# A change to a kernel

A Trainium2 kernel in raw Bass. Each change is traced through the code before it is run; then its result is given, and at the end why.

## The inputs

From the reference program:

~~~python
kernel_name = 'mk_flamingo_gated_d1_seqx_r4_53f67a'
~~~

The reference program's inputs, by name, type and shape:

~~~text
x: float32 [4, 512, 512]
itok_BxS_13_99985: int32 [4, 512]
ctx_2048: float32 [4, 512, 512]
g_xattn: float32 [1]
g_ffn: float32 [1]
L0_ffn_Wr: float32 [512, 8]
L0_ffn_br: float32 [8]
L0_ffn_Wd: float32 [8, 512, 16]
L0_ffn_bd: float32 [8, 16]
L0_ffn_Wu: float32 [8, 16, 512]
L0_ffn_bu: float32 [8, 512]
~~~

## The kernel

This version passes the check below. Parts that the changes do not touch are left out, as marked.

~~~python
import numpy as np
import concourse.bass as bass
from concourse import mybir
from contextlib import ExitStack
def kernel_body(
    nc: bass.Bass,
    x: bass.AP,
    tok: bass.AP,
    ctx_w: bass.AP,
    g_xattn: bass.AP,
    g_ffn: bass.AP,
    Wr: bass.AP,
    br: bass.AP,
    Wd: bass.AP,
    bd: bass.AP,
    Wu: bass.AP,
    bu: bass.AP,
    out: bass.AP,
):
    fp32, fp16 = mybir.dt.float32, mybir.dt.float16
    i32, u32 = mybir.dt.int32, mybir.dt.uint32
    ALU = mybir.AluOpType
    ACT = mybir.ActivationFunctionType
    AX = mybir.AxisListType
    P = 128
    B, S, D = x.shape
    N = B * S
    E = ctx_w.shape[0]
    KC = D // P
    C = N // P
    T = N // P
    NP = T + E - 1
    LATE = E - 1
    VOCAB = 25000
    PER_EXPERT = VOCAB // E
    EF, _, R = Wd.shape
    ER = EF * R
    HC = ER + EF
    BONUS = 3.0 * (1.0 - min(1 / 1250, 1.0))
    EPS = 1e-5
    WK = 10
    PK = 15
    SB = 127 + 63 + WK
    ONE_EXP = float(1 << 23)
# ... lines 45 to 47 left out
    with ctx:
        def sb(name, shape, dt=fp32):
            return ctx.enter_context(nc.sbuf_tensor(name, shape, dt))
        def pb(name, shape, dt=fp32):
            return ctx.enter_context(nc.psum_tensor(name, shape, dt))
        def sem(name):
            return ctx.enter_context(nc.semaphore(name))
        ident = sb("ident", [P, P])
        before = sb("before", [P, P])
        ones = sb("ones", [P, P])
        slot_no = sb("slot_no", [P, P])
# ... lines 59 to 130 left out
        Q = 32
# ... lines 132 to 144 left out
        out_coef = sb("out_coef", [P, 1])
        xs = sb("xs", [P, 2 * T, D])
        x1 = xs[:, T:2 * T, :]
        st1 = sb("st1", [P, 6])
        mv1 = sb("mv1", [P, 2])
        st2 = sb("st2", [P, 6])
        mv2 = sb("mv2", [P, 2])
        ve = sb("ve", [P, 2, T])
        rs = sb("rs", [P, 2, T])
# ... lines 154 to 164 left out
        h2T_lo = sb("h2T_lo", [P, KC, P], fp16)
        hid = sb("hid", [P, HC])
        top8 = sb("top8", [P, 8])
        arg8 = sb("arg8", [P, 8], u32)
        arg8f = sb("arg8f", [P, 8])
        gate_cell = sb("gate_cell", [P, 5])
        gap = sb("gap", [P, 1])
        half_tanh = sb("half_tanh", [P, 1])
        half_first = sb("half_first", [P, EF])
        half_second = sb("half_second", [P, EF])
        half_sum = sb("half_sum", [P, EF])
        half_dif = sb("half_dif", [P, EF])
        w8 = sb("w8", [P, EF])
        weighted = sb("weighted", [P, ER])
        w_rep = sb("w_rep", [P, 3, Q])
        wtT_hi = sb("wtT_hi", [P, P], fp16)
# ... lines 181 to 188 left out
        ps_wT = pb("ps_wT", [P, KC, P])
        ps_o = pb("ps_o", [P, D])
        s_tok = sem("s_tok")
        s_wload = [sem(f"s_wload{e}") for e in range(E)]
# ... lines 193 to 238 left out
        stats2 = sem("stats2")
        aggr2 = sem("aggr2")
        rstd2 = sem("rstd2")
        rs_step = sem("rs_step")
        normed2 = sem("normed2")
# ... lines 244 to 246 left out
        hid_mm = sem("hid_mm")
        hid_done = sem("hid_done")
        top_done = sem("top_done")
        arg_done = sem("arg_done")
        argf_done = sem("argf_done")
        gap_done = sem("gap_done")
        tanh_done = sem("tanh_done")
        halves_done = sem("halves_done")
        mix_done = sem("mix_done")
        w8_done = sem("w8_done")
        weighted_done = sem("weighted_done")
        wtT_done = sem("wtT_done")
        wtT_hi_done = sem("wtT_hi_done")
        wtT_lo_done = sem("wtT_lo_done")
        o_mm = sem("o_mm")
        out_done = sem("out_done")
        block = ctx.enter_context(nc.Block())
        def some(n, off, i):
            return 0 <= i + off < n
        def pipeline(eng, step, first, pairs, tiles):
            def work(i):
                return ([(some(NP, off, i), i + off == 0) for off in pairs]
                        + [(some(T, off, i), i + off == 0) for off in tiles])
            end = max(NP - min(pairs), T - min(tiles))
            while first < end:
                last = first + 1
                while last < end and work(last) == work(first):
                    last += 1
                if last == first + 1:
                    step(first, first)
                else:
                    odd = (last - first) % 2
                    if odd:
                        step(first, first)
                    with eng.Fori(0, (last - first) // 2) as n:
                        step(n * 2 + (first + odd), first)
                        step(n * 2 + (first + odd + 1), first)
                first = last
        def col(k):
            return bass.ds(k, 1)
        def flat(row):
            return row.rearrange("p o d -> p (o d)")
        def wait_last(eng, done, k):
            if not (isinstance(k, int) and k == 0):
                eng.wait_ge(done, k)
        AHEAD = 4
        w_banks = [[ps_pT, ps_y, ps_wT, ps_o], [ps_h2T, ps_pT, ps_y, ps_wT],
                   [ps_y, ps_h2T, ps_wT, ps_o], [ps_h2T, ps_wT, ps_o, ps_hid]]
        def w_bank(e, kc):
            bank = w_banks[e][kc]
            return bank[:, :, :].rearrange("p c q -> p (c q)") if len(bank.shape) == 3 else bank[:, :]
        def last_in_bank(e, kc):
            before_it = [n + 1 for n in range(e * KC + kc)
                         if w_banks[n // KC][n % KC] is w_banks[e][kc]]
            return before_it[-1] if before_it else 0
        @block.sync
        def _(sp):
            sp.dma_start(tok_i[:, :], tok.rearrange("b (q c) -> (b q) c", c=C)).then_inc(s_tok, 16)
            def load_weights(e):
                sp.dma_start(w_nat[:, e, :, :], ctx_w[e, :, :].rearrange("(c p) k -> p c k", p=P))\
                  .then_inc(s_wload[e], 16)
            load_weights(0)
            load_weights(1)
            load_weights(2)
            for t in range(T):
                sp.wait_ge(s_gather[t], 16)
                sp.sem_inc(x_in, 1)
                if t == 0:
                    sp.dma_start(gates_in[:, 0:1], g_xattn.rearrange("(a n) -> a n", a=1).to_broadcast([P, 1])).then_inc(s_gates_in, 16)
                    sp.dma_start(gates_in[:, 1:2], g_ffn.rearrange("(a n) -> a n", a=1).to_broadcast([P, 1])).then_inc(s_gates_in, 16)
                    load_weights(3)
                    sp.dma_start(b_in[:, 0:ER], bd.rearrange("(a e) r -> a (e r)", a=1).to_broadcast([P, ER])).then_inc(s_small, 16)
                    sp.dma_start(b_in[:, ER:HC], br.rearrange("(a e) -> a e", a=1).to_broadcast([P, EF])).then_inc(s_small, 16)
                    sp.dma_start(wr_nat[:, :, :], Wr.rearrange("(p c) e -> p c e", c=KC)).then_inc(s_small, 16)
                    sp.dma_start(wd_nat[:, :, :, :], Wd.rearrange("e (p c) r -> p e (c r)", c=KC)).then_inc(s_small, 16)
                    sp.dma_start(wu_nat[:, :], Wu.rearrange("e r d -> (e r) d")).then_inc(s_small, 16)
                    sp.wait_ge(s_const, 2)
                    for n in range(3):
                        sp.dma_start(bu_nat[n * Q:n * Q + EF, :], bu[:, :]).then_inc(s_small, 16)
            sp.wait_ge(s_scatter, 16 * T)
        @block.gpsimd
        def _(pool):
            g = nc.gpsimd
            g.memset(neg_half[:, :], -0.5).then_inc(s_pool, 1)
            g.memset(before[:, :], 1.0).then_inc(s_pool, 1)
            g.memset(ident[:, :], 0.0).then_inc(s_pool, 1)
            g.memset(ones[:, :], 1.0)
            pool.wait_ge(s_pool, 3)
            g.affine_select(out=ident[:, :], in_=ident[:, :], compare_op=ALU.not_equal, fill=1.0,
                            base=0, pattern=[[-1, P]], channel_multiplier=1)
            g.affine_select(out=before[:, :], in_=before[:, :], compare_op=ALU.is_gt, fill=0.0,
                            base=0, pattern=[[1, P]], channel_multiplier=-1)
            g.iota(row_id1[:, :], pattern=[[1, C]], base=1, channel_multiplier=C,
                   allow_small_or_imprecise_dtypes=True)
            g.iota(pair_no[:, :], pattern=[[1, NP]], base=0, channel_multiplier=0,
                   allow_small_or_imprecise_dtypes=True)
            g.iota(slot_no[:, :], pattern=[[1, P]], base=0, channel_multiplier=0,
                   allow_small_or_imprecise_dtypes=True).then_inc(s_const, 1)
            g.memset(bu_nat[:, :], 0.0)
            g.memset(w_rep[:, :, :], 0.0)
            g.memset(sq_parts[:, :], 0.0).then_inc(s_const, 1)
            pool.wait_ge(s_gather_rows, 1)
            def gather(t):
                if t < T:
                    g.indirect_dma_start(
                        out=xs[:, t, :], out_offset=None, in_=x_rows[:, :],
                        in_offset=bass.IndirectOffsetOnAxis(ap=rows_of[:, t:t + 1], axis=0),
                    ).then_inc(s_gather[t], 16)
            for t in range(AHEAD):
                gather(t)
            steps = [0]
            def then(ins):
                steps[0] += 1
                ins.then_inc(rs_step, 1)
                pool.wait_ge(rs_step, steps[0])
            def rstd(n, mv, k, done):
                then(g.tensor_scalar(ve[:, n, k:k + 1], mv[:, 1:2], EPS, None, ALU.add))
                then(g.tensor_tensor(rs[:, n, k:k + 1], ve[:, n, k:k + 1], neg_half[:, :], ALU.pow))
                g.tensor_scalar(mrs[:, n, k:k + 1], mv[:, 0:1], -1.0, rs[:, n, k:k + 1],
                                ALU.mult, ALU.mult).then_inc(done, 1)
            for i in range(-3, T + LATE + 3):
                if some(T, 3, i):
                    pool.wait_ge(aggr1, i + 4)
                    rstd(0, mv1, i + 3, rstd1)
                gather(i + 3 + AHEAD)
                k = i - 1 - LATE
                if 0 <= k < T:
                    pool.wait_ge(aggr2, k + 1)
                    rstd(1, mv2, k, rstd2)
                k = i - 3 - LATE
                if 0 <= k < T:
                    pool.wait_ge(out_done, k + 1)
                    g.indirect_dma_start(
                        out=out_rows[:, :],
                        out_offset=bass.IndirectOffsetOnAxis(ap=rows_of[:, k:k + 1], axis=0),
                        in_=x1[:, k, :], in_offset=None,
                    ).then_inc(s_scatter, 16)
        @block.tensor
        def _(pe):
            mm, tr = nc.tensor.matmul, nc.tensor.transpose
            def w_blocks(e, blocks=range(KC)):
                pe.wait_ge(s_wload[e], 16)
                for kc in blocks:
                    if last_in_bank(e, kc):
                        pe.wait_ge(s_wlo, last_in_bank(e, kc))
                    for c in range(KC):
                        last = tr(w_bank(e, kc)[:, c * P:(c + 1) * P],
                                  w_nat[:, e, c, kc * P:(kc + 1) * P], ident[:, :])
                    last.then_inc(s_wT, 1)
            def top_norms_T(e):
                pe.wait_ge(s_partsq, e + 1)
                if e:
                    pe.wait_ge(s_scale, e)
                tr(ps_hid[0:1, 0:P], part_sq[:, e:e + 1], ident[:, :]).then_inc(s_sqT, 1)
            def top_norm(e):
                pe.wait_ge(s_topsq, e + 1)
                mm(ps_hid[:, P:P + 1], ones[0:1, :], top_sq[:, e:e + 1],
                   start=True, stop=True).then_inc(s_topall, 1)
            pe.wait_ge(s_const, 1)
            pe.wait_ge(s_counts, 1)
            mm(ps_hid[:, 0:E], before[:, :], per_row[:, :], start=True, stop=True)
            mm(ps_hid[:, E:2 * E], ones[:, :], per_row[:, :], start=True, stop=True).then_inc(s_rows_mm, 1)
            w_blocks(0)
            pe.wait_ge(s_hot, 1)
            for c in range(C):
                last = mm(ps_hT[:, 0, 0:T], hot_slot[:, c, :], hot_tile[:, c, :],
                          start=(c == 0), stop=(c == C - 1))
            last.then_inc(s_rows_mm, 1)
# ... lines 415 to 424 left out
            def split_product(ps, lhs_hi, lhs_lo, e):
                for kc in range(KC):
                    hi = w_hi[:, bass.ds(e, 1), kc, :].rearrange("p e n -> p (e n)")
                    lo = w_lo[:, bass.ds(e, 1), kc, :].rearrange("p e n -> p (e n)")
                    mm(ps[:, :], lhs_hi[:, kc, :], hi, start=(kc == 0), stop=False)
                    mm(ps[:, :], lhs_hi[:, kc, :], lo, start=False, stop=False)
                    last = mm(ps[:, :], lhs_lo[:, kc, :], hi, start=False, stop=(kc == KC - 1))
                return last
            def expert_of(k):
                return pe.value_load(expert_i[0:1, col(k)], min_val=0, max_val=E - 1)
            def step(i, i0):
                e_last = expert_of(i - 1) if some(NP, -1, i0) else None
                e_now = expert_of(i) if some(NP, 0, i0) else None
                if some(T, -3 - LATE, i0):
                    k = i - 3 - LATE
                    pe.wait_ge(h2T_lo_done, k + 1)
                    wait_last(pe, hid_done, k)
                    for c in range(KC):
                        mm(ps_hid[:, 0:HC], h2T_hi[:, c, :], w_in_hi[:, c, :], start=(c == 0), stop=False)
                        mm(ps_hid[:, 0:HC], h2T_hi[:, c, :], w_in_lo[:, c, :], start=False, stop=False)
                        last = mm(ps_hid[:, 0:HC], h2T_lo[:, c, :], w_in_hi[:, c, :],
                                  start=False, stop=(c == KC - 1))
                    last.then_inc(hid_mm, 1)
                if some(T, -4 - LATE, i0):
                    k = i - 4 - LATE
                    pe.wait_ge(wtT_lo_done, k + 1)
                    wait_last(pe, out_done, k)
                    mm(ps_o[:, :], wtT_hi[:, :], wu_hi[:, :], start=True, stop=False)
                    mm(ps_o[:, :], wtT_hi[:, :], wu_lo[:, :], start=False, stop=False)
                    mm(ps_o[:, :], wtT_lo[:, :], wu_hi[:, :], start=False, stop=False)
                    mm(ps_o[:, :], gwT[:, :], bu3[:, :], start=False, stop=True).then_inc(o_mm, 1)
                if some(NP, -1, i0):
                    k = i - 1
                    pe.wait_ge(prod_done, k + 1)
                    for c in range(KC):
                        last = tr(ps_pT[:, c, :], prod[:, c * P:(c + 1) * P], ident[:, :])
                    last.then_inc(pT_done, 1)
                if some(NP, 0, i0):
                    k = i
                    if isinstance(i, int) and i < E:
                        pe.wait_ge(s_wlo, (i + 1) * KC)
                    pe.wait_ge(hT_lo_done, k + 1)
                    split_product(ps_a, hT_hi, hT_lo, e_now).then_inc(a_done, 1)
                if some(NP, 1, i0):
                    k = i + 1
                    pe.wait_ge(normed1, k + 1)
                    for c in range(KC):
                        last = tr(ps_hT[:, c, :], h[:, c * P:(c + 1) * P], ident[:, :])
                    last.then_inc(hT_done, 1)
                if some(T, -2 - LATE, i0):
                    k = i - 2 - LATE
                    pe.wait_ge(normed2, k + 1)
                    for c in range(KC):
                        last = tr(ps_h2T[:, c, :], h2[:, c, :], ident[:, :])
                    last.then_inc(h2T_done, 1)
                if some(T, -3 - LATE, i0):
                    k = i - 3 - LATE
                    pe.wait_ge(weighted_done, k + 1)
                    wait_last(pe, wtT_lo_done, k)
                    tr(ps_wT[:, 0, :], weighted[:, :], ident[:, :])
                    tr(ps_wT[0:Q3, 1, :], w_rep[:, :, :].rearrange("p a q -> p (a q)"),
                       ident[:, :]).then_inc(wtT_done, 1)
                if some(NP, -1, i0):
                    k = i - 1
                    pe.wait_ge(pT_lo_done, k + 1)
                    wait_last(pe, x1_done, k)
                    if isinstance(k, int) and k == 0:
                        pe.wait_ge(s_wlo, 2 * KC + 1)
                    split_product(ps_y, pT_hi, pT_lo, e_last).then_inc(y_done, 1)
            step(-1, -1)
            top_norms_T(2)
            w_blocks(1, range(1, KC))
            top_norm(2)
            pe.wait_ge(s_expert, 1)
            step(0, 0)
            w_blocks(2)
            step(1, 1)
            top_norms_T(3)
            w_blocks(3, range(0, KC - 1))
            top_norm(3)
            pe.wait_ge(s_scale, E)
            w_blocks(3, range(KC - 1, KC))
            step(2, 2)
            step(3, 3)
            pe.wait_ge(s_ffn_part, 1)
            mm(ps_hid[:, 0:2], ones[:, :], ffn_parts[:, :], start=True, stop=True).then_inc(s_ffn_tot, 1)
            step(4, 4)
            step(5, 5)
            pe.wait_ge(s_ffn_w, 1)
            pipeline(pe, step, 6, (-1, 0, 1), (-2 - LATE, -3 - LATE, -4 - LATE))
        @block.scalar
        def _(act):
            a = nc.scalar.activation
            def square_sums(e, blocks=range(KC)):
                act.wait_ge(s_wload[e], 16)
                for c in blocks:
                    act.wait_ge(s_sq, 1 + e * KC + c)
                    a(sq_act[:, :], w_nat[:, e, c, :], ACT.Square,
                      accum_out=row_sq[:, e, c:c + 1]).then_inc(s_sq, 1)
            def high_parts(e):
                act.wait_ge(s_scale, e + 1)
                for kc in range(KC):
                    act.wait_ge(s_wT, e * KC + kc + 1)
                    a(w_hi[:, e, kc, :], w_bank(e, kc), ACT.Copy, scale=s_w[:, e:e + 1]).then_inc(s_whi, 1)
            def ffn_squares():
                act.wait_ge(s_small, 16 * 8)
                act.wait_ge(s_sq, 1 + E * KC)
                parts = [(wd_nat[:, :, :, :], sq_act[:, :].rearrange("p (e c r) -> p e c r", c=KC, r=R), P),
                         (wr_nat[:, :, :], sq_act[:, 0:KC * EF].rearrange("p (c e) -> p c e", e=EF), P),
                         (b_in[0:1, :], sq_act[0:1, 0:HC], 1),
                         (wu_nat[:, :], sq_act[:, :], ER),
                         (bu_nat[0:EF, :], sq_act[0:EF, :], EF)]
                act.wait_ge(s_ffn_scale, 1)
                for n, (src, dst, rows) in enumerate(parts):
# ... lines 539 to 541 left out
            def ffn_high_parts():
                act.wait_ge(s_ffn_scale, 2)
                a(w_in_hi[:, :, 0:ER].rearrange("p c (e r) -> p e c r", r=R), wd_nat[:, :, :, :],
                  ACT.Copy, scale=s_ffn[:, 0:1])
                a(w_in_hi[:, :, ER:HC], wr_nat[:, :, :], ACT.Copy, scale=s_ffn[:, 0:1])
                a(wu_hi[:, :], wu_nat[:, :], ACT.Copy, scale=s_ffn[:, 1:2])
                a(bu3[:, :], bu_nat[:, :], ACT.Copy, scale=s_ffn[0:Q3, 1:2]).then_inc(s_ffn_hi, 1)
            def step(i, i0):
                if some(NP, -1, i0):
                    k = i - 1
                    act.wait_ge(pT_done, k + 1)
                    wait_last(act, y_done, k)
                    a(pT_hi[:, :, :], ps_pT[:, :, :], ACT.Copy).then_inc(pT_hi_done, 1)
                if some(T, -3 - LATE, i0):
                    k = i - 3 - LATE
                    act.wait_ge(gap_done, k + 1)
                    a(half_tanh[:, :], gap[:, :], ACT.Tanh, scale=half_inv[:, :]).then_inc(tanh_done, 1)
                if some(T, -2 - LATE, i0):
                    k = i - 2 - LATE
                    act.wait_ge(rstd2, k + 1)
                    wait_last(act, h2T_done, k)
                    a(h2[:, :, :], x1[:, col(k), :].rearrange("p o (q c) -> p c (o q)", c=KC),
                      ACT.Identity, bias=mrs[:, 1, col(k)], scale=rs[:, 1, col(k)]).then_inc(normed2, 1)
                if some(NP, 0, i0):
                    k = i
                    act.wait_ge(a_done, k + 1)
                    a(silu[:, :], ps_a[:, :], ACT.Silu, scale=inv_t[:, col(k)]).then_inc(silu_done, 1)
                if some(NP, 1, i0):
                    k = i + 1
                    act.wait_ge(hT_done, k + 1)
                    wait_last(act, a_done, k)
                    a(hT_hi[:, :, :], ps_hT[:, :, :], ACT.Copy).then_inc(hT_hi_done, 1)
                if some(T, -2 - LATE, i0):
                    k = i - 2 - LATE
                    act.wait_ge(h2T_done, k + 1)
                    wait_last(act, hid_mm, k)
                    a(h2T_hi[:, :, :], ps_h2T[:, :, :], ACT.Copy).then_inc(h2T_hi_done, 1)
                if some(T, -3 - LATE, i0):
                    k = i - 3 - LATE
                    act.wait_ge(wtT_done, k + 1)
                    wait_last(act, o_mm, k)
                    a(wtT_hi[:, :], ps_wT[:, 0, :], ACT.Copy)
                    a(gwT[:, :], ps_wT[0:Q3, 1, :], ACT.Copy).then_inc(wtT_hi_done, 1)
                if some(NP, 2, i0):
                    k = i + 2
                    tile = (0 if isinstance(k, int) and k == 0 else
                            act.value_load(pair_tile_i[0:1, col(k)], min_val=0, max_val=T - 1))
                    act.wait_ge(rstd1, k + 1 if some(T, 2, i0) else T)
                    wait_last(act, hT_done, k)
                    a(h[:, :], flat(xs[:, col(tile), :]), ACT.Identity,
                      bias=mrs[:, 0, col(tile)], scale=rs[:, 0, col(tile)]).then_inc(normed1, 1)
            act.wait_ge(s_pool, 1)
            a(sq_act[0:1, 0:1], neg_half[0:1, :], ACT.Silu).then_inc(s_sq, 1)
# ... lines 595 to 620 left out
        def _(dve):
            v = nc.vector
            steps = [0]
            def then(ins):
                steps[0] += 1
                ins.then_inc(s_route, 1)
                dve.wait_ge(s_route, steps[0])
# ... lines 628 to 634 left out
            then(last)
            then(v.tensor_tensor(member[:, :, :], ge[:, 0:E, :], ge[:, 1:E + 1, :], ALU.subtract))
            v.reduce_sum(per_row[:, :], member[:, :, :], axis=AX.X).then_inc(s_counts, 1)
            then(v.tensor_tensor_scan(run[:, :], member[:, :, :].rearrange("p e c -> p (e c)"),
                                      zeros[:, :], 0.0, ALU.add, ALU.add))
            then(v.tensor_copy(prev_end[:, 1:E],
                               run[:, :].rearrange("p (e c) -> p e c", c=C)[:, 0:E - 1, C - 1]))
            then(v.reduce_sum(token_e[:, :], ge[:, 1:E, :].rearrange("p e c -> p c e"), axis=AX.X))
            dve.wait_ge(s_const, 1)
            v.tensor_copy(slot_no16[:, :], slot_no[:, :])
            dve.wait_ge(s_rows_mm, 1)
            totals = ps_hid[:, E:2 * E]
            then(v.scalar_tensor_tensor(shift[:, :], ps_hid[:, 0:E], -1.0, prev_end[:, :],
                                        ALU.add, ALU.subtract))
            then(v.tensor_tensor(shift[:, :], shift[:, :], totals, ALU.subtract))
            then(v.tensor_tensor_scan(end_slot[:, :], totals, zeros[:, 0:E], 0.0, ALU.add, ALU.add))
            v.tensor_copy(start_i[:, :], end_slot[:, 0:E - 1])
            then(v.tensor_tensor(shift[:, :], shift[:, :], end_slot[:, :], ALU.add))
            v.tensor_scalar(start_i[:, :], start_i[:, :], 7, None, ALU.logical_shift_right)
            then(v.tensor_tensor(cand[:, :, :], run[:, :].rearrange("p (e c) -> p e c", c=C),
                                 shift[:, :].unsqueeze(2).to_broadcast([P, E, C]), ALU.add))
            v.tensor_copy(start_f[:, :], start_i[:, :])
            then(v.tensor_tensor(cand[:, :, :], cand[:, :, :], member[:, :, :], ALU.mult))
            v.tensor_tensor(first_pair[:, :], start_f[:, :], pair_no[:, 1:E], ALU.add)
            then(v.reduce_sum(slot1[:, :], cand[:, :, :].rearrange("p e c -> p c e"), axis=AX.X))
            then(v.tensor_copy(slot_i[:, :], slot1[:, :]))
# ... lines 661 to 664 left out
            v.tensor_tensor(hot_slot[:, :, :], in_tile_f[:, :].unsqueeze(2).to_broadcast([P, C, P]),
                            slot_no16[:, :].unsqueeze(1).to_broadcast([P, C, P]), ALU.is_equal)
            then(v.tensor_tensor(is_tile[:, :, :], tile_f[:, :].unsqueeze(2).to_broadcast([P, C, T]),
                                 pair_no[:, 0:T].unsqueeze(1).to_broadcast([P, C, T]), ALU.is_equal))
            v.tensor_tensor(hot_tile[:, :, :], is_tile[:, :, :],
                            row_id1[:, :].unsqueeze(2).to_broadcast([P, C, T]),
                            ALU.mult).then_inc(s_hot, 1)
            then(v.tensor_tensor(pair_f[:, :], tile_f[:, :], token_e[:, :], ALU.add))
            def top_rows(e):
                dve.wait_ge(s_sq, 1 + (e + 1) * KC)
                v.reduce_max(part_sq[:, e:e + 1], row_sq[:, e, :], axis=AX.X).then_inc(s_partsq, 1)
            def top_row(e):
                dve.wait_ge(s_sqT, e + 1)
                v.reduce_max(top_sq[:, e:e + 1], ps_hid[0:1, 0:P], axis=AX.X).then_inc(s_topsq, 1)
            def scale(e):
                dve.wait_ge(s_topall, e + 1)
                then(v.tensor_copy(top_all[:, e:e + 1], ps_hid[:, P:P + 1]))
                then(v.tensor_scalar(half_exp[:, e:e + 1], top_all[:, e:e + 1].bitcast(i32), 24, None,
                                     ALU.logical_shift_right))
                v.tensor_scalar(scale_w[:, e:e + 1], half_exp[:, e:e + 1], -ONE_EXP, SB * ONE_EXP,
                                ALU.mult, ALU.add).then_inc(s_scale, 1)
            def low_parts(e, blocks=range(KC)):
                for kc in blocks:
                    dve.wait_ge(s_whi, e * KC + kc + 1)
                    v.scalar_tensor_tensor(w_lo[:, e, kc, :], w_bank(e, kc), s_w[:, e:e + 1],
                                           w_hi[:, e, kc, :],
                                           ALU.mult, ALU.subtract).then_inc(s_wlo, 1)
            def row_numbers():
                dve.wait_ge(s_rows_mm, 2)
                v.tensor_scalar(rows_of[:, :], ps_hT[:, 0, 0:T], -1.0, None, ALU.add)\
                 .then_inc(s_gather_rows, 1)
            def hot_pairs():
                v.tensor_tensor(hot_pair[:, :, :], pair_f[:, :].unsqueeze(2).to_broadcast([P, C, NP]),
                                pair_no[:, :].unsqueeze(1).to_broadcast([P, C, NP]),
                                ALU.is_equal).then_inc(s_hot_pair, 1)
            def pairs_experts():
                for e in range(E - 1):
                    last = v.tensor_scalar(past[:, e, :], pair_no[:, :], first_pair[:, e:e + 1], None, ALU.is_ge)
                then(last)
                then(v.reduce_sum(expert_f[:, :], past[:, :, :].rearrange("p e t -> p t e"), axis=AX.X))
            def pairs_tiles():
                then(v.tensor_tensor(pair_tile[:, :], pair_no[:, :], expert_f[:, :], ALU.subtract))
                then(v.tensor_scalar(pair_tile[:, :], pair_tile[:, :], float(T - 1), None, ALU.min))
                v.tensor_copy(pair_tile_i[:, :], pair_tile[:, :])
                v.memset(again[:, 0:1], 0.0)
                then(v.tensor_tensor(again[:, 1:NP], pair_tile[:, 1:NP], pair_tile[:, 0:NP - 1], ALU.is_equal))
                then(v.scalar_tensor_tensor(source_f[:, :], again[:, :], float(T), pair_tile[:, :],
                                            ALU.mult, ALU.add))
                v.tensor_copy(source_i[:, :], source_f[:, :])
                dve.wait_ge(s_rows_mm, 3)
# ... lines 715 to 717 left out
            def tables(p0, p1):
                cols, seen = slice(p0, p1), min(p1, E)
                then(v.tensor_copy(half_exp_f[:, 0:seen], half_exp[:, 0:seen]))
                for e in range(seen):
                    last = v.tensor_scalar(exp_of[:, e, cols], expert_f[:, cols], float(e),
                                           half_exp_f[:, e:e + 1], ALU.is_equal, ALU.mult)
                then(last)
                then(v.reduce_sum(exp_t[:, cols], exp_of[:, 0:seen, cols].rearrange("p e t -> p t e"),
                                  axis=AX.X))
                v.tensor_scalar(prod_bits[:, cols], exp_t[:, cols], -ONE_EXP, (SB - PK) * ONE_EXP,
                                ALU.mult, ALU.add)
                then(v.tensor_scalar(inv_bits[:, cols], exp_t[:, cols], ONE_EXP, (254 - SB) * ONE_EXP,
                                     ALU.mult, ALU.add))
                then(v.tensor_tensor(inv2[:, cols], inv_t[:, cols], inv_t[:, cols], ALU.mult))
                then(v.tensor_tensor(inv3[:, cols], inv2[:, cols], inv_t[:, cols], ALU.mult))
# ... lines 733 to 738 left out
            def router_bias():
                dve.wait_ge(s_small, 16 * 8)
                v.tensor_scalar(b_in[:, ER:HC], b_in[:, ER:HC], BONUS, None, ALU.add)\
                 .then_inc(s_ffn_scale, 1)
            def ffn_scales():
                dve.wait_ge(s_ffn_sq, 5)
                then(v.reduce_sum(ffn_parts[:, 0:1], sq_parts[:, 0:3], axis=AX.X))
                then(v.tensor_scalar(ffn_parts[0:1, 0:1], ffn_parts[0:1, 0:1], 1.0, None, ALU.add))
                v.reduce_sum(ffn_parts[:, 1:2], sq_parts[:, 3:5], axis=AX.X).then_inc(s_ffn_part, 1)
                dve.wait_ge(s_ffn_tot, 1)
                then(v.tensor_copy(ffn_tot[:, :], ps_hid[:, 0:2]))
                then(v.tensor_scalar(ffn_half[:, :], ffn_tot[:, :].bitcast(i32), 24, None,
                                     ALU.logical_shift_right))
                then(v.tensor_scalar(ffn_inv_bits[:, :], ffn_half[:, :], ONE_EXP, (254 - SB) * ONE_EXP,
                                     ALU.mult, ALU.add))
                then(v.tensor_scalar(ffn_bits[:, :], ffn_half[:, :], -ONE_EXP, SB * ONE_EXP,
                                     ALU.mult, ALU.add))
                then(v.tensor_tensor(inv_both[:, :], s_ffn_inv[:, 0:1], s_ffn_inv[:, 1:2], ALU.mult))
                then(v.tensor_tensor(out_coef[:, :], inv_both[:, :], gates[:, 1:2], ALU.mult))
                v.tensor_scalar(half_inv[:, :], s_ffn_inv[:, 0:1], 0.5, None, ALU.mult)\
                 .then_inc(s_ffn_scale, 1)
            def ffn_low_parts():
                v.tensor_scalar(b_s[:, :], b_in[:, :], s_ffn[:, 0:1], None, ALU.mult)
                dve.wait_ge(s_ffn_hi, 1)
                for c in range(KC):
                    v.scalar_tensor_tensor(w_in_lo[:, c, 0:ER].rearrange("p (e r) -> p e r", r=R),
                                           wd_nat[:, :, c, :], s_ffn[:, 0:1],
                                           w_in_hi[:, c, 0:ER].rearrange("p (e r) -> p e r", r=R),
                                           ALU.mult, ALU.subtract)
                v.scalar_tensor_tensor(w_in_lo[:, :, ER:HC], wr_nat[:, :, :], s_ffn[:, 0:1],
                                       w_in_hi[:, :, ER:HC], ALU.mult, ALU.subtract)
                v.scalar_tensor_tensor(wu_lo[:, :], wu_nat[:, :], s_ffn[:, 1:2], wu_hi[:, :],
                                       ALU.mult, ALU.subtract)
                low = slice(2 * Q, 2 * Q + EF)
                v.scalar_tensor_tensor(bu3[low, :], bu_nat[low, :], s_ffn[low, 1:2], bu3[low, :],
                                       ALU.mult, ALU.subtract).then_inc(s_ffn_w, 1)
            def gate(n):
                v.memset(gate_cell[:, n:n + 1], 0.0)
            def statistics1(k):
                dve.wait_ge(x_in, k + 1)
                wait_last(dve, aggr1, k)
                gate(0)
                v.bn_stats(st1[:, :], xs[:, col(k), :].rearrange("p o d -> p (o d)")).then_inc(stats1, 1)
                dve.wait_ge(stats1, k + 1)
                wait_last(dve, rstd1, k)
                gate(1)
                v.bn_aggr(mv1[:, :], st1[:, :]).then_inc(aggr1, 1)
            def hT_low(k):
                dve.wait_ge(hT_hi_done, k + 1)
                v.tensor_tensor(hT_lo[:, :, :], ps_hT[:, :, :], hT_hi[:, :, :],
                                ALU.subtract).then_inc(hT_lo_done, 1)
            def step(i, i0):
                if some(NP, -1, i0):
                    k = i - 1
                    dve.wait_ge(pT_hi_done, k + 1)
                    v.tensor_tensor(pT_lo[:, :, :], ps_pT[:, :, :], pT_hi[:, :, :],
                                    ALU.subtract).then_inc(pT_lo_done, 1)
                if some(T, -3 - LATE, i0):
                    k = i - 3 - LATE
                    dve.wait_ge(tanh_done, k + 1)
                    dve.wait_ge(mix_done, k + 1)
                    wait_last(dve, wtT_done, k)
                    v.scalar_tensor_tensor(w8[:, :], half_dif[:, :], half_tanh[:, :], half_sum[:, :],
                                           ALU.mult, ALU.add).then_inc(w8_done, 1)
                    dve.wait_ge(w8_done, k + 1)
                    v.scalar_tensor_tensor(
                        weighted[:, :].rearrange("p (e r) -> p e r", r=R),
                        hid[:, 0:ER].rearrange("p (e r) -> p e r", r=R), 0.0,
                        w8[:, :].unsqueeze(2).to_broadcast([P, EF, R]), ALU.max, ALU.mult)
                    v.tensor_scalar(w_rep[:, :, 0:EF], w8[:, :].unsqueeze(1).to_broadcast([P, 3, EF]),
                                    s_ffn[:, 0:1], None, ALU.mult).then_inc(weighted_done, 1)
                if some(T, 3, i0):
                    statistics1(i + 3)
                if some(NP, 0, i0):
                    k = i
                    dve.wait_ge(silu_done, k + 1)
                    v.scalar_tensor_tensor(prod[:, :], ps_a[:, :], prod_t[:, col(k)], silu[:, :],
                                           ALU.mult, ALU.mult).then_inc(prod_done, 1)
                if some(NP, 1, i0):
                    hT_low(i + 1)
                if some(T, -2 - LATE, i0):
                    k = i - 2 - LATE
                    dve.wait_ge(h2T_hi_done, k + 1)
                    v.tensor_tensor(h2T_lo[:, :, :], ps_h2T[:, :, :], h2T_hi[:, :, :],
                                    ALU.subtract).then_inc(h2T_lo_done, 1)
                if some(T, -3 - LATE, i0):
                    k = i - 3 - LATE
                    dve.wait_ge(wtT_hi_done, k + 1)
                    v.tensor_tensor(wtT_lo[:, :], ps_wT[:, 0, :], wtT_hi[:, :], ALU.subtract)
                    v.tensor_tensor(gwT[Q:Q + EF, :], ps_wT[Q:Q + EF, 1, :], gwT[Q:Q + EF, :],
                                    ALU.subtract).then_inc(wtT_lo_done, 1)
                if some(NP, -1, i0):
                    k = i - 1
                    tile = dve.value_load(pair_tile_i[0:1, col(k)], min_val=0, max_val=T - 1)
                    source = dve.value_load(source_i[0:1, col(k)], min_val=0, max_val=2 * T - 1)
                    dve.wait_ge(y_done, k + 1)
                    wait_last(dve, x1_done, k)
                    v.scalar_tensor_tensor(flat(x1[:, col(tile), :]), ps_y[:, :], y_t[:, col(k)],
                                           flat(xs[:, col(source), :]),
                                           ALU.mult, ALU.add).then_inc(x1_done, 1)
                if some(T, -1 - LATE, i0):
                    k = i - 1 - LATE
                    dve.wait_ge(x1_done, i)
                    wait_last(dve, aggr2, k)
                    gate(2)
                    v.bn_stats(st2[:, :], flat(x1[:, col(k), :])).then_inc(stats2, 1)
                    dve.wait_ge(stats2, k + 1)
                    wait_last(dve, rstd2, k)
                    gate(3)
                    v.bn_aggr(mv2[:, :], st2[:, :]).then_inc(aggr2, 1)
                if some(T, -2 - LATE, i0):
                    k = i - 2 - LATE
                    dve.wait_ge(hid_mm, k + 1)
                    wait_last(dve, weighted_done, k)
                    v.tensor_tensor(hid[:, :], ps_hid[:, 0:HC], b_s[:, :], ALU.add).then_inc(hid_done, 1)
                    dve.wait_ge(hid_done, k + 1)
                    gate(4)
                    v.max(top8[:, :], hid[:, ER:HC]).then_inc(top_done, 1)
                    dve.wait_ge(top_done, k + 1)
                    v.tensor_tensor(gap[:, :], top8[:, 0:1], top8[:, 1:2], ALU.subtract).then_inc(gap_done, 1)
                    v.max_index(arg8[:, :], top8[:, :], hid[:, ER:HC]).then_inc(arg_done, 1)
                    dve.wait_ge(arg_done, k + 1)
                    v.tensor_copy(arg8f[:, :], arg8[:, :]).then_inc(argf_done, 1)
                    dve.wait_ge(argf_done, k + 1)
                    v.tensor_scalar(half_first[:, :], slot_no[:, 0:EF], arg8f[:, 0:1], 0.5,
                                    ALU.is_equal, ALU.mult)
                    v.tensor_scalar(half_second[:, :], slot_no[:, 0:EF], arg8f[:, 1:2], 0.5,
                                    ALU.is_equal, ALU.mult).then_inc(halves_done, 1)
                    dve.wait_ge(halves_done, k + 1)
                    v.tensor_tensor(half_sum[:, :], half_first[:, :], half_second[:, :], ALU.add)
                    v.tensor_tensor(half_dif[:, :], half_first[:, :], half_second[:, :],
                                    ALU.subtract).then_inc(mix_done, 1)
                if some(T, -3 - LATE, i0):
                    k = i - 3 - LATE
                    row = flat(x1[:, col(k), :])
                    dve.wait_ge(o_mm, k + 1)
                    v.scalar_tensor_tensor(row, ps_o[:, :], out_coef[:, :], row,
                                           ALU.mult, ALU.add).then_inc(out_done, 1)
            top_rows(0)
            row_numbers()
            hot_pairs()
            top_row(0)
            top_rows(1)
            pairs_experts()
            scale(0)
            top_row(1)
            statistics1(0)
            scale(1)
            low_parts(0, range(0, 2))
            pairs_tiles()
            statistics1(1)
            top_rows(2)
            low_parts(0, range(2, KC))
            top_row(2)
            hT_low(0)
            statistics1(2)
            scale(2)
            tables(0, 3)
            low_parts(1)
            step(0, 0)
            top_rows(3)
            low_parts(2)
            step(1, 1)
            top_row(3)
            scale(3)
            low_parts(3)
            tables(3, NP)
            router_bias()
            step(2, 2)
            step(3, 3)
            ffn_scales()
            step(4, 4)
            ffn_low_parts()
            pipeline(dve, step, 5, (-1, 0, 1), (3, -1 - LATE, -2 - LATE, -3 - LATE))
_INS = ['x', 'itok_BxS_13_99985', 'ctx_2048', 'g_xattn', 'g_ffn', 'L0_ffn_Wr', 'L0_ffn_br',
        'L0_ffn_Wd', 'L0_ffn_bd', 'L0_ffn_Wu', 'L0_ffn_bu']
_OUTS = [((4, 512, 512), 'float32')]
def kernel(**inputs):
    import numpy as _np
    import concourse.bacc as _bacc
    from concourse import mybir as _mybir
    from concourse.bass_utils import run_bass_kernel_spmd as _run
    nc = _bacc.Bacc("TRN2", target_bir_lowering=False, num_devices=1)
    arrays, args = {}, []
    for name in _INS:
        a = _np.ascontiguousarray(inputs[name])
        arrays[f"in_{name}_dram"] = a
        args.append(nc.dram_tensor(f"in_{name}_dram", a.shape, _mybir.dt.from_np(a.dtype), kind="ExternalInput").ap())
    for i, (shape, dtype) in enumerate(_OUTS):
        dt = _mybir.dt.from_np(_np.dtype(dtype))
        args.append(nc.dram_tensor(f"out_{i}_dram", shape, dt, kind="ExternalOutput").ap())
    kernel_body(nc, *args)
    r = _run(nc, [arrays], core_ids=[0])
    got = tuple(r.results[0][f"out_{i}_dram"] for i in range(len(_OUTS)))
    return got[0]
~~~

## The check

Each version is built for the chip and then run in the instruction-level simulator with its race detector on. The run must end, and the outputs must be finite and agree with the reference within bounds. A version can fail by a data race, a semaphore race, a deadlock, NaN or inf, wrong values, a read of memory that it has not written, or a refusal by the build. The simulator fills memory that was never written with NaN and refuses most reads of bytes that still belong to an earlier tile.

## Change 1, to the kernel above

~~~diff
--- before.py
+++ after.py
@@ -312,9 +312,11 @@
                 sp.wait_ge(s_gather[t], 16)
                 sp.sem_inc(x_in, 1)
                 if t == 0:
+                    load_weights(3)
+                if t == 1:
                     sp.dma_start(gates_in[:, 0:1], g_xattn.rearrange("(a n) -> a n", a=1).to_broadcast([P, 1])).then_inc(s_gates_in, 16)
                     sp.dma_start(gates_in[:, 1:2], g_ffn.rearrange("(a n) -> a n", a=1).to_broadcast([P, 1])).then_inc(s_gates_in, 16)
-                    load_weights(3)
+                if t == AHEAD - 1:
                     sp.dma_start(b_in[:, 0:ER], bd.rearrange("(a e) r -> a (e r)", a=1).to_broadcast([P, ER])).then_inc(s_small, 16)
                     sp.dma_start(b_in[:, ER:HC], br.rearrange("(a e) -> a e", a=1).to_broadcast([P, EF])).then_inc(s_small, 16)
                     sp.dma_start(wr_nat[:, :, :], Wr.rearrange("(p c) e -> p c e", c=KC)).then_inc(s_small, 16)
@@ -364,7 +366,19 @@
                 then(g.tensor_tensor(rs[:, n, k:k + 1], ve[:, n, k:k + 1], neg_half[:, :], ALU.pow))
                 g.tensor_scalar(mrs[:, n, k:k + 1], mv[:, 0:1], -1.0, rs[:, n, k:k + 1],
                                 ALU.mult, ALU.mult).then_inc(done, 1)
-            for i in range(-3, T + LATE + 3):
+            def choice(k):
+                pool.wait_ge(arg_done, k + 1)
+                then(g.tensor_copy(arg8f[:, :], arg8[:, :]))
+                if k:
+                    pool.wait_ge(w8_done, k)
+                g.tensor_scalar(half_first[:, :], slot_no[:, 0:EF], arg8f[:, 0:1], 0.5,
+                                ALU.is_equal, ALU.mult)
+                then(g.tensor_scalar(half_second[:, :], slot_no[:, 0:EF], arg8f[:, 1:2], 0.5,
+                                     ALU.is_equal, ALU.mult))
+                g.tensor_tensor(half_sum[:, :], half_first[:, :], half_second[:, :], ALU.add)
+                g.tensor_tensor(half_dif[:, :], half_first[:, :], half_second[:, :],
+                                ALU.subtract).then_inc(mix_done, 1)
+            for i in range(-3, T + LATE + 4):
                 if some(T, 3, i):
                     pool.wait_ge(aggr1, i + 4)
                     rstd(0, mv1, i + 3, rstd1)
@@ -374,6 +388,9 @@
                     pool.wait_ge(aggr2, k + 1)
                     rstd(1, mv2, k, rstd2)
                 k = i - 3 - LATE
+                if 0 <= k < T:
+                    choice(k)
+                k = i - 4 - LATE
                 if 0 <= k < T:
                     pool.wait_ge(out_done, k + 1)
                     g.indirect_dma_start(
@@ -788,11 +805,28 @@
                 v.tensor_tensor(hT_lo[:, :, :], ps_hT[:, :, :], hT_hi[:, :, :],
                                 ALU.subtract).then_inc(hT_lo_done, 1)
             def step(i, i0):
+                if some(T, -4 - LATE, i0):
+                    k = i - 4 - LATE
+                    row = flat(x1[:, col(k), :])
+                    dve.wait_ge(o_mm, k + 1)
+                    v.scalar_tensor_tensor(row, ps_o[:, :], out_coef[:, :], row,
+                                           ALU.mult, ALU.add).then_inc(out_done, 1)
+                if some(T, -3 - LATE, i0):
+                    k = i - 3 - LATE
+                    dve.wait_ge(hid_done, k + 1)
+                    gate(4)
+                    v.max(top8[:, :], hid[:, ER:HC]).then_inc(top_done, 1)
+                    dve.wait_ge(top_done, k + 1)
+                    wait_last(dve, mix_done, k)
+                    v.tensor_tensor(gap[:, :], top8[:, 0:1], top8[:, 1:2], ALU.subtract).then_inc(gap_done, 1)
+                    v.max_index(arg8[:, :], top8[:, :], hid[:, ER:HC]).then_inc(arg_done, 1)
                 if some(NP, -1, i0):
                     k = i - 1
                     dve.wait_ge(pT_hi_done, k + 1)
                     v.tensor_tensor(pT_lo[:, :, :], ps_pT[:, :, :], pT_hi[:, :, :],
                                     ALU.subtract).then_inc(pT_lo_done, 1)
+                if some(T, 3, i0):
+                    statistics1(i + 3)
                 if some(T, -3 - LATE, i0):
                     k = i - 3 - LATE
                     dve.wait_ge(tanh_done, k + 1)
@@ -807,8 +841,6 @@
                         w8[:, :].unsqueeze(2).to_broadcast([P, EF, R]), ALU.max, ALU.mult)
                     v.tensor_scalar(w_rep[:, :, 0:EF], w8[:, :].unsqueeze(1).to_broadcast([P, 3, EF]),
                                     s_ffn[:, 0:1], None, ALU.mult).then_inc(weighted_done, 1)
-                if some(T, 3, i0):
-                    statistics1(i + 3)
                 if some(NP, 0, i0):
                     k = i
                     dve.wait_ge(silu_done, k + 1)
@@ -851,29 +883,6 @@
                     dve.wait_ge(hid_mm, k + 1)
                     wait_last(dve, weighted_done, k)
                     v.tensor_tensor(hid[:, :], ps_hid[:, 0:HC], b_s[:, :], ALU.add).then_inc(hid_done, 1)
-                    dve.wait_ge(hid_done, k + 1)
-                    gate(4)
-                    v.max(top8[:, :], hid[:, ER:HC]).then_inc(top_done, 1)
-                    dve.wait_ge(top_done, k + 1)
-                    v.tensor_tensor(gap[:, :], top8[:, 0:1], top8[:, 1:2], ALU.subtract).then_inc(gap_done, 1)
-                    v.max_index(arg8[:, :], top8[:, :], hid[:, ER:HC]).then_inc(arg_done, 1)
-                    dve.wait_ge(arg_done, k + 1)
-                    v.tensor_copy(arg8f[:, :], arg8[:, :]).then_inc(argf_done, 1)
-                    dve.wait_ge(argf_done, k + 1)
-                    v.tensor_scalar(half_first[:, :], slot_no[:, 0:EF], arg8f[:, 0:1], 0.5,
-                                    ALU.is_equal, ALU.mult)
-                    v.tensor_scalar(half_second[:, :], slot_no[:, 0:EF], arg8f[:, 1:2], 0.5,
-                                    ALU.is_equal, ALU.mult).then_inc(halves_done, 1)
-                    dve.wait_ge(halves_done, k + 1)
-                    v.tensor_tensor(half_sum[:, :], half_first[:, :], half_second[:, :], ALU.add)
-                    v.tensor_tensor(half_dif[:, :], half_first[:, :], half_second[:, :],
-                                    ALU.subtract).then_inc(mix_done, 1)
-                if some(T, -3 - LATE, i0):
-                    k = i - 3 - LATE
-                    row = flat(x1[:, col(k), :])
-                    dve.wait_ge(o_mm, k + 1)
-                    v.scalar_tensor_tensor(row, ps_o[:, :], out_coef[:, :], row,
-                                           ALU.mult, ALU.add).then_inc(out_done, 1)
             top_rows(0)
             row_numbers()
             hot_pairs()
@@ -909,7 +918,7 @@
             ffn_scales()
             step(4, 4)
             ffn_low_parts()
-            pipeline(dve, step, 5, (-1, 0, 1), (3, -1 - LATE, -2 - LATE, -3 - LATE))
+            pipeline(dve, step, 5, (-1, 0, 1), (3, -1 - LATE, -2 - LATE, -3 - LATE, -4 - LATE))
 _INS = ['x', 'itok_BxS_13_99985', 'ctx_2048', 'g_xattn', 'g_ffn', 'L0_ffn_Wr', 'L0_ffn_br',
         'L0_ffn_Wd', 'L0_ffn_bd', 'L0_ffn_Wu', 'L0_ffn_bu']
 _OUTS = [((4, 512, 512), 'float32')]
~~~

### Trace

1. The hunks in order.
 - SP loop: `load_weights(3)` stays at t==0, the `gates_in` loads move to t==1, and the `s_small` loads with `sp.wait_ge(s_const, 2)` move to t==AHEAD-1.
 - Pool, new `choice(k)`: waits `arg_done` and `w8_done`; writes `arg8f`, `half_first`, `half_second`, `half_sum`, `half_dif`; increments `rs_step` and `mix_done`. The loop end grows by one.
 - Pool loop body: `choice(i-3-LATE)` is placed after `rstd(1, ...)`; the scatter moves to k=i-4-LATE.
 - DVE step start: the output combine (`ps_o`, `x1`, `out_done`) moves to k=i-4-LATE; `v.max`, `gap` and `max_index` move to k=i-3-LATE.
 - DVE: `statistics1(i+3)` now precedes the weighted block.
 - DVE: the old top-8, halves and mix block and the old output block are removed.
 - DVE `pipeline` offsets gain -4-LATE.

2. Constants. The output is (4, 512, 512), so N=2048, D=512, T=16, KC=4. Four weight loads and four rows of `w_banks` give E=4, so LATE=3 and NP=19. Pool runs i=-3..22. On DVE, `end = max(19+1, 16+7)` = 23, so the last step is 22. `some(16,-7,22)` holds for k=15, so the last output block runs. Pool's last scatter is k=22-7=15. The trip counts agree.

3. SP. Can the later small loads be starved? At t=3 SP has waited `s_gather[3]`, and Pool issues gathers 0..3 before its loop, with AHEAD=4. `s_const` reaches 2 before these gathers. The small loads number b_in 2, wr 1, wd 1, wu 1 and bu 3, which is 8, matching `16 * 8`. `x_in` for t=0..3 is raised before the small loads at each t, and `statistics1(0..2)` need only 1..3. The `s_gates_in` consumer is in left-out lines, but the increment count is unchanged. Nothing closes a cycle here.

4. Operands of `choice`. `g.tensor_copy(arg8f, arg8)` converts u32 to fp32 in SBUF. `slot_no`, the halves, the sum and the difference are all SBUF tensors, so the rule that GpSimd has no PSUM access is kept. A pointer scalar in `g.tensor_scalar` is a form already in `rstd`. `slot_no` is written by Pool's `iota`, long before and behind many waits. Each read of a fresh result on Pool has `then` in front: the copy to `arg8f` is waited, and `half_second` is waited. Is `half_first` covered by the wait on `half_second` alone? Each Q7 core works its own 16 partitions in order and all operands keep the same partitions, so core k finishes its `half_first` share before its `half_second` share. The wait is on the later instruction of that same queue.

5. Buffer reuse. `half_sum(k)` overwrites what w8(k-1) read; `pool.wait_ge(w8_done, k)` closes that. `arg8(k)` overwrites what choice(k-1) read; `wait_last(dve, mix_done, k)` closes that. `hid(k+1)` is written after the wait on `weighted_done` k+1, itself behind `mix_done` k+1, which lies behind `arg_done`. `max_index(k)` has then read `hid`. These orders hold if the waits can be met at all.

6. PE against the new output block. In DVE step i, o_mm for k=i-7 is waited first. PE issues it in step i after hid_mm(i-6), which needs `h2T_lo_done` i-5 from DVE step i-1, and after `wtT_lo_done` i-6, also from DVE step i-1. `wait_last(pe, out_done, i-7)` is met by the output block of DVE step i-1. No cycle.

7. Who can deliver `mix_done`? The weighted block in DVE step i, k=i-6, keeps
 `dve.wait_ge(tanh_done, k + 1)`
 `dve.wait_ge(mix_done, k + 1)`.
 `tanh_done` comes from ACT after `gap_done`, which DVE now raises earlier in the same step, and ACT's prior pT_hi needs only PE's transposes. That wait is met. The only remaining increment of `mix_done` is the last line of Pool's `choice(k)`, since the DVE increment was removed.

8. What stands ahead of `choice(i-6)` in Pool's iteration i? In order:
 - `pool.wait_ge(aggr1, i + 4)`, raised by `statistics1(i+3)`. DVE now issues it before the weighted block of step i, so this wait is met.
 - `gather(i + 7)`, which needs nothing.
 - k=i-4, `pool.wait_ge(aggr2, k + 1)`, that is aggr2 ≥ i-3.
 - only then `choice(i-6)`.

9. Where is `aggr2` raised? DVE's second statistics block has `if some(T, -1 - LATE, i0)`, k=i-4, and `v.bn_aggr(mv2...).then_inc(aggr2, 1)`. It stands in step i after the weighted block, after prod, hT_low and h2T_low, and after the x1 update. Is the value needed by Pool already present from an earlier DVE step? Step 4 gives aggr2=1, step 5 gives 2, step 6 gives 3.

10. By hand.
 - i=4: Pool waits aggr2≥1; DVE step 4 has no weighted block (some(16,-6,4) is false), so it reaches bn_aggr. Met.
 - i=5: Pool waits aggr2≥2; step 5 likewise has no weighted block. Met; at its end hid(0) is formed.
 - i=6: DVE does max(0), gap_done=1 and arg_done=1, then pT_lo(5), `statistics1(9)` with aggr1=10, then waits tanh_done≥1 (met) and mix_done≥1. Pool passes aggr1≥10 and rstd(0,9), issues gather(13), then k=2 waits aggr2≥3. aggr2 is 2, and the third increment lies behind DVE's mix_done wait. choice(0) lies behind Pool's aggr2 wait. Each waits on the other.

11. Can anything else break the cycle? The Pool instructions are one stream in program order, and so are the DVE ones. A wait blocks what follows on its engine. `aggr2` has no other writer, nor has `mix_done`. `statistics1` at its new place frees only the `aggr1` wait. The left-out lines named in the DVE code lie in earlier setup code; the step body and Pool's loop are printed in full. A middle trip such as i=10 has the same form, but is not reached.

12. Before step 6 no new access runs apart from the moved SP loads, which step 3 found ordered as printed. The forecast is a deadlock at i=6: DVE at `mix_done` 1, Pool at `aggr2` 3, on every schedule. PE, ACT and SP then stall behind them, and the run cannot end. No possible race ranks above this certain cycle.

Verdict before the run: it deadlocks (chance of passing: 3 in 100).

### Result

The version deadlocked.

~~~text
DeadlockException: Deadlock detected!
simulate(): machine quiescent with 30 timeline(s) still parked — deadlock:
  core 0 I-1470: parked on SemWait { wait: SyncWait { sync_type: semaphore, id: 184, ant_name: Some("weighted_done"), wait_mode: sem_ge_imm, wait_value: Some(1), wait_reg: None }, receive_overhead_ns: 29 }
  core 0 I-234: parked on SemWait { wait: SyncWait { sync_type: semaphore, id: 167, ant_name: Some("aggr2"), wait_mode: sem_ge_imm, wait_value: Some(3), wait_reg: None }, receive_overhead_ns: 35 }
[cut]
~~~

## Trying a fix

Step 10 found it: the message's `aggr2` ≥ 3 is Pool's wait for k=2 at i=6. `weighted_done` ≥ 1 is PE's wait in step 6, downstream of DVE's unmet `mix_done` ≥ 1. The rest is cut. `choice(k)` must precede the `aggr2` wait; moving that call keeps the offload.

~~~diff
--- before.py
+++ after.py
@@ -384,11 +384,11 @@
                     rstd(0, mv1, i + 3, rstd1)
                 gather(i + 3 + AHEAD)
+                k = i - 3 - LATE
+                if 0 <= k < T:
+                    choice(k)
                 k = i - 1 - LATE
                 if 0 <= k < T:
                     pool.wait_ge(aggr2, k + 1)
                     rstd(1, mv2, k, rstd2)
-                k = i - 3 - LATE
-                if 0 <= k < T:
-                    choice(k)
                 k = i - 4 - LATE
                 if 0 <= k < T:
~~~

In iteration i, `choice(i-6)` now needs only `arg_done` from the start of DVE step i and `w8_done` from step i-1. DVE then passes `mix_done` and reaches `aggr2`. Its `rstd2` wait is met by Pool's previous iteration, so no reverse cycle forms. The `rs_step` counts still follow program order. The remaining risk is a race in `choice`, which the deadlock hid; the printed waits appear to order its buffers. Chance of passing: 86 in 100.

The patched version passed the check.

The pass confirms that putting `choice(k)` ahead of the `aggr2` wait lets the run end with no race reported; no chip ran the patched version. This cures the fault and keeps the offload, though `rstd(1, ...)` now follows `choice` on Pool. The forecast's "now needs only `arg_done`" is false: up to i=12, `pool.wait_ge(aggr1, i + 4)` also stands ahead, met by `statistics1(i+3)` before DVE's `mix_done` wait.

## Why change 1 failed

The deciding rule comes from the code: each engine's stream is in order, and a blocked wait holds what follows. In the passing kernel DVE made `mix_done` itself, in the preceding step, so Pool's order did not stand ahead of that increment. A chip would hang too (not run): the Trainium skill's page "Debugging Trainium Hangs" lists unsatisfiable semaphore waits as a cause.

The trace in hindsight. Step 10 decided it, and it holds. Recounted, T=16, NP=19, last step 22, eight `s_small` loads and aggr1≥10 at i=6 all hold.

Step 7 is false where it says "ACT's prior pT_hi needs only PE's transposes": that block also has `wait_last(act, y_done, k)`, which at i=6 needs `y_done` 5, from PE's product in step 5. It is met, so the conclusion stands.

The use of `s_gates_in` in step 3 rested on left-out lines. The deadlocked run could not test the orders of steps 4 and 5. The patched version keeps those accesses, ran them for every k, and the check reported no race and no second fault.

To carry over. When work moves from one in-order engine to another, list every wait ahead of it in the new stream and check that no such wait needs, directly or through other engines, an increment that comes only after the moved work has finished.
